# Slot schedule of the attention block in the fused macaron kernel: order of the first group's q and k projections, timing of the second-FFN layer-norm statistics, and ordering for the spread of k

A Trainium2 kernel in raw Bass, reviewed for correctness before it was run.

## The reference

~~~python
import numpy as np
import jax
import jax.numpy as jnp
def _softmax(x, axis=-1):
    return jax.nn.softmax(x, axis=axis)
def _gelu(x):
    return jax.nn.gelu(x, approximate=True)
def _silu(x):
    return jax.nn.silu(x)
def _sigmoid(x):
    return jax.nn.sigmoid(x)
def _layernorm(x, axis=-1, eps=1e-05):
    m = jnp.mean(x, axis=axis, keepdims=True)
    v = jnp.var(x, axis=axis, keepdims=True)
    return (x - m) / jnp.sqrt(v + eps)
def _scatter_add(tgt, idx, src, axis=0):
    return tgt.at[idx].add(src)
def _segment_sum(src, seg, n):
    return jax.ops.segment_sum(src, seg, n)
kernel_name = 'mk_macaron_d1_jaxref_r4_dad05e'
def setup_inputs(seed: int=0):
    np.random.seed(seed)
    _w = jnp.asarray
    def _L0_attn_setup():
        import jax, jax.numpy as jnp
        import numpy as np
        DIM = 512
        HEADS = 16
        HEAD_DIM = DIM // HEADS
        CHUNK = 128
        B, N = (4, 512)
        def _rmsnorm(x, w, eps):
            return x * jax.lax.rsqrt(jnp.mean(x * x, axis=-1, keepdims=True) + eps) * w
        def _weight_quant(w):
            scale = 1.0 / jnp.clip(jnp.mean(jnp.abs(w)), 1e-05, None)
            q = jnp.clip(jnp.round(w * scale), -1.0, 1.0) / scale
            return w + jax.lax.stop_gradient(q - w)
        def _forward(x, qkv_w, qkv_norm_w, proj_w, proj_norm_w, norm_w, s):
            Bb, Nn, C = x.shape
            H, D, T = (HEADS, HEAD_DIM, CHUNK)
            nc = Nn // T
            eps = jnp.finfo(x.dtype).eps
            scale = D ** (-0.5)
            h = _rmsnorm(x, qkv_norm_w, eps)
            qkv = h @ _weight_quant(qkv_w).T
            qkv = qkv.reshape(Bb, Nn, 3, H, D)
            q, k, v = (qkv[:, :, 0], qkv[:, :, 1], qkv[:, :, 2])
            def chunks(t):
                return t.reshape(Bb, nc, T, H, D).transpose(1, 0, 3, 2, 4)
            qc, kc, vc = (chunks(q), chunks(k), chunks(v))
            tt = jnp.arange(T, dtype=x.dtype)
            lam_t = jnp.exp(-s[:, None] * tt)
            lam_rev = jnp.exp(-s[:, None] * (T - tt))
            diff = tt[:, None] - tt[None, :]
            mask = jnp.where(diff >= 0, jnp.exp(-s[:, None, None] * diff), 0.0)
            lam_T = jnp.exp(-s * T)[:, None, None]
            def step(S, qkv_c):
                qi, ki, vi = qkv_c
                scores = jnp.einsum('bhtd,bhsd,hts->bhts', qi, ki, mask)
                intra = jnp.einsum('bhts,bhsd->bhtd', scores, vi)
                cross = jnp.einsum('bhtd,ht,bhde->bhte', qi, lam_t, S)
                o = scale * (intra + cross)
                kv = jnp.einsum('bhtd,ht,bhte->bhde', ki, lam_rev, vi)
                return (lam_T * S + kv, o)
            S0 = jnp.zeros((Bb, H, D, D), x.dtype)
            _, outs = jax.lax.scan(step, S0, (qc, kc, vc))
            out = outs.transpose(1, 0, 3, 2, 4).reshape(Bb, Nn, C)
            out = _rmsnorm(out, norm_w, 1e-06)
            out = _rmsnorm(out, proj_norm_w, eps) @ _weight_quant(proj_w).T
            return out
        key = jax.random.key(seed)
        ks = jax.random.split(key, 3)
        x = jax.random.normal(ks[0], (B, N, DIM), jnp.float32)
        bound = float(1.0 / np.sqrt(DIM))
        qkv_w = jax.random.uniform(ks[1], (3 * DIM, DIM), jnp.float32, -bound, bound)
        proj_w = jax.random.uniform(ks[2], (DIM, DIM), jnp.float32, -bound, bound)
        return {'x': x, 'qkv_w': qkv_w, 'qkv_norm_w': jnp.ones((DIM,), jnp.float32), 'proj_w': proj_w, 'proj_norm_w': jnp.ones((DIM,), jnp.float32), 'norm_w': jnp.ones((DIM,), jnp.float32), 's': jnp.full((HEADS,), 0.02, jnp.float32)}
    _L0_attn_in = _L0_attn_setup()
    def _L0_ffn_setup():
        import jax, jax.numpy as jnp
        import numpy as np
        B, S, D, H = (4, 512, 512, 2048)
        def fwht(x):
            orig_shape = x.shape
            n = orig_shape[-1]
            x = x.reshape(-1, n)
            h = 1
            while h < n:
                xb = x.reshape(-1, n // (2 * h), 2, h)
                a = xb[:, :, 0, :]
                b = xb[:, :, 1, :]
                x = jnp.stack([a + b, a - b], axis=2).reshape(-1, n)
                h *= 2
            scale = jnp.asarray(1.0 / np.sqrt(n), dtype=x.dtype)
            return (x * scale).reshape(orig_shape)
        key = jax.random.key(seed)
        kx, k1, k2, k3 = jax.random.split(key, 4)
        x = jax.random.normal(kx, (B, S, D), dtype=jnp.float32)
        W1 = jax.random.normal(k1, (H, D), dtype=jnp.float32) * (1.0 / np.sqrt(D))
        W2 = jax.random.normal(k2, (D, H), dtype=jnp.float32) * (1.0 / np.sqrt(H))
        W3 = jax.random.normal(k3, (H, D), dtype=jnp.float32) * (1.0 / np.sqrt(D))
        return {'x': x, 'W1': W1, 'W2': W2, 'W3': W3}
    _L0_ffn_in = _L0_ffn_setup()
    _d = {'L0_attn_x': _L0_attn_in['x'], 'L0_attn_qkv_w': _L0_attn_in['qkv_w'], 'L0_attn_qkv_norm_w': _L0_attn_in['qkv_norm_w'], 'L0_attn_proj_w': _L0_attn_in['proj_w'], 'L0_attn_proj_norm_w': _L0_attn_in['proj_norm_w'], 'L0_attn_norm_w': _L0_attn_in['norm_w'], 'L0_attn_s': _L0_attn_in['s'], 'L0_ffn_W1': _L0_ffn_in['W1'], 'L0_ffn_W2': _L0_ffn_in['W2'], 'L0_ffn_W3': _L0_ffn_in['W3']}
    _x0 = _d['L0_attn_x']
    _d['L0_attn_x'] = jax.random.normal(jax.random.fold_in(jax.random.key(seed), 1), (8, 512, 512), dtype=_x0.dtype)
    del _x0
    return _d
def reference(L0_attn_x, L0_attn_qkv_w, L0_attn_qkv_norm_w, L0_attn_proj_w, L0_attn_proj_norm_w, L0_attn_norm_w, L0_attn_s, L0_ffn_W1, L0_ffn_W2, L0_ffn_W3):
    def _L0_attn_ref(x, qkv_w, qkv_norm_w, proj_w, proj_norm_w, norm_w, s):
        import jax, jax.numpy as jnp
        import numpy as np
        DIM = 512
        HEADS = 16
        HEAD_DIM = DIM // HEADS
        CHUNK = 128
        B, N = (4, 512)
        def _rmsnorm(x, w, eps):
            return x * jax.lax.rsqrt(jnp.mean(x * x, axis=-1, keepdims=True) + eps) * w
        def _weight_quant(w):
            scale = 1.0 / jnp.clip(jnp.mean(jnp.abs(w)), 1e-05, None)
            q = jnp.clip(jnp.round(w * scale), -1.0, 1.0) / scale
            return w + jax.lax.stop_gradient(q - w)
        def _forward(x, qkv_w, qkv_norm_w, proj_w, proj_norm_w, norm_w, s):
            Bb, Nn, C = x.shape
            H, D, T = (HEADS, HEAD_DIM, CHUNK)
            nc = Nn // T
            eps = jnp.finfo(x.dtype).eps
            scale = D ** (-0.5)
            h = _rmsnorm(x, qkv_norm_w, eps)
            qkv = h @ _weight_quant(qkv_w).T
            qkv = qkv.reshape(Bb, Nn, 3, H, D)
            q, k, v = (qkv[:, :, 0], qkv[:, :, 1], qkv[:, :, 2])
            def chunks(t):
                return t.reshape(Bb, nc, T, H, D).transpose(1, 0, 3, 2, 4)
            qc, kc, vc = (chunks(q), chunks(k), chunks(v))
            tt = jnp.arange(T, dtype=x.dtype)
            lam_t = jnp.exp(-s[:, None] * tt)
            lam_rev = jnp.exp(-s[:, None] * (T - tt))
            diff = tt[:, None] - tt[None, :]
            mask = jnp.where(diff >= 0, jnp.exp(-s[:, None, None] * diff), 0.0)
            lam_T = jnp.exp(-s * T)[:, None, None]
            def step(S, qkv_c):
                qi, ki, vi = qkv_c
                scores = jnp.einsum('bhtd,bhsd,hts->bhts', qi, ki, mask)
                intra = jnp.einsum('bhts,bhsd->bhtd', scores, vi)
                cross = jnp.einsum('bhtd,ht,bhde->bhte', qi, lam_t, S)
                o = scale * (intra + cross)
                kv = jnp.einsum('bhtd,ht,bhte->bhde', ki, lam_rev, vi)
                return (lam_T * S + kv, o)
            S0 = jnp.zeros((Bb, H, D, D), x.dtype)
            _, outs = jax.lax.scan(step, S0, (qc, kc, vc))
            out = outs.transpose(1, 0, 3, 2, 4).reshape(Bb, Nn, C)
            out = _rmsnorm(out, norm_w, 1e-06)
            out = _rmsnorm(out, proj_norm_w, eps) @ _weight_quant(proj_w).T
            return out
        return _forward(x, qkv_w, qkv_norm_w, proj_w, proj_norm_w, norm_w, s)
    def _L0_ffn_ref(x, W1, W2, W3):
        import jax, jax.numpy as jnp
        import numpy as np
        B, S, D, H = (4, 512, 512, 2048)
        def fwht(x):
            orig_shape = x.shape
            n = orig_shape[-1]
            x = x.reshape(-1, n)
            h = 1
            while h < n:
                xb = x.reshape(-1, n // (2 * h), 2, h)
                a = xb[:, :, 0, :]
                b = xb[:, :, 1, :]
                x = jnp.stack([a + b, a - b], axis=2).reshape(-1, n)
                h *= 2
            scale = jnp.asarray(1.0 / np.sqrt(n), dtype=x.dtype)
            return (x * scale).reshape(orig_shape)
        up_gate = jnp.einsum('bsd,hd->bsh', x, W1)
        up_lin = jnp.einsum('bsd,hd->bsh', x, W3)
        hidden = jax.nn.silu(up_gate) * up_lin
        hidden = fwht(hidden)
        out = jnp.einsum('bsh,dh->bsd', hidden, W2)
        return out
    x = L0_attn_x
    x = x + 0.5 * _L0_ffn_ref(_layernorm(x, axis=-1), L0_ffn_W1, L0_ffn_W2, L0_ffn_W3)
    x = x + _L0_attn_ref(_layernorm(x, axis=-1), L0_attn_qkv_w, L0_attn_qkv_norm_w, L0_attn_proj_w, L0_attn_proj_norm_w, L0_attn_norm_w, L0_attn_s)
    x = x + 0.5 * _L0_ffn_ref(_layernorm(x, axis=-1), L0_ffn_W1, L0_ffn_W2, L0_ffn_W3)
    return x
_drawn_inputs = setup_inputs
def setup_inputs(seed=0):
    import zlib
    import numpy as np
    out = dict(_drawn_inputs(seed))
    spreads = {'L0_attn_qkv_norm_w': (1.0, 0.2),
     'L0_attn_proj_norm_w': (1.0, 0.2),
     'L0_attn_norm_w': (1.0, 0.2),
     'L0_attn_s': (0.019999999552965164, 0.2)}
    factors = {}
    for name, (base, spread) in spreads.items():
        noise = np.random.default_rng([zlib.crc32(name.encode()), seed]).standard_normal(out[name].shape)
        drawn = base * np.exp(spread * noise) if base else spread * noise
        out[name] = jnp.asarray(drawn.astype(out[name].dtype))
    for name, factor in factors.items():
        out[name] = (out[name] * factor).astype(out[name].dtype)
    return out
~~~

## The kernel before

This version failed with a data race:

~~~text
RaceCondition: Single-core race (core 0)
READ(zt) without proper synchronization with prior op WRITE(zt) that updates flipped1 to 96, but this READ only waited on flipped1 >= 80. The prior op is SDMA packets on HWDGE queue of SP (qSPDynamicHW) engines 0,1,2,3,4,5,6,7,8,9,10,11,12,13,14,15 (#169 on engine 0).
Prior Instruction I-366 :  SP DmaTransposeAnt wait:S[ln_lo]>=12 out=[dt.float16@zt_set+384:[[4096, 128], [512, 8], [1, 128]]] in=[dt.float16@cent_set+2048:[[3072, 128], [1, 1024]]] tile_src_rows=16 tile_src_cols=128  update:S[flipped1]+=16
Current Instruction I-16227 :  PE Matmult wait:S[a_free0]>=2 out=[dt.float32@a_bank0_set:[[512, 128], [1, 512]]] in=[dt.float16@zt_set:[[4096, 128], [1, 512]], dt.float16@wqkv_set+512:[[6144, 128], [1, 128]]] start_tensor_calc=True stop_tensor_calc=False tile_size=(128, 128) tile_position=(0, 0) 
~~~

Parts that the change does not touch are left out, as marked.

~~~python
from contextlib import ExitStack
import numpy as np
import concourse.bass as bass
from concourse import mybir
ALU = mybir.AluOpType
ACT = mybir.ActivationFunctionType
AX = mybir.AxisListType
F32 = mybir.dt.float32
F16 = mybir.dt.float16
I32 = mybir.dt.int32
P = 128
EXPONENT = 0x7F800000
LN_EPS = 1e-5
RMS_EPS = float(np.finfo(np.float32).eps)
OUT_NORM_EPS = 1e-6
TINY = 1e-30
X_SCALE = 2.0 ** 11
W_SCALE = 2.0 ** 15
PRE_SCALE = 2.0 ** 14
QKV_SCALE = 2.0 ** 6
SCORE_SCALE = 2.0 ** -20
STATE_SCALE = 2.0 ** -23
def macaron_kernel(nc, x, qkv_w, qkv_norm_w, proj_w, proj_norm_w, norm_w, s, w1, w2, w3, out):
    B, T, D = x.shape
    H = w1.shape[0]
    HEADS = s.shape[0]
    HD = D // HEADS
    TT = T // P
    KT = D // P
    HT = H // P
    HG = P // HD
    GROUPS = HEADS // HG
    QKV_T = 3 * D // P
    PROJ_T = D // P
    QK_SCALE = float(HD) ** -0.5
    STAGES = 4
    FOURTHS = 4
    BUTTERFLIES = HT.bit_length() - 2
    CHUNKS = 4
    TERNS = 4
    assert (D, T, HG, QKV_T, PROJ_T, HT) == (512, 512, 4, 12, 4, 16)
    HID_SCALE = W_SCALE / D / 4
    FAST = 3
    PAIRS = HT // 2
    HALF = T // 2
    COMBOS = 7
    OUTS = 7
    ctx = ExitStack()
    with ctx:
        def sb(name, shape, dt=F32):
            return ctx.enter_context(nc.sbuf_tensor(name, shape, dt))
        def sem(name):
            return ctx.enter_context(nc.semaphore(name))
# ... lines 54 to 100 left out
        BLOCKS = 3
# ... lines 102 to 110 left out
        parts_dram = nc.dram_tensor("parts_dram", [2, 2, P, 2, T], F16, kind="Internal").ap()
        x1_dram = nc.dram_tensor("x1_dram", [B, P, TT, D], F32, kind="Internal").ap()
        x2_dram = nc.dram_tensor("x2_dram", [B, P, TT, D], F32, kind="Internal").ap()
        hid_dram = nc.dram_tensor("hid_dram", [HT, P, 2, T], F16, kind="Internal").ap()
        wproj_dram = nc.dram_tensor("wproj_dram", [P, KT, D], F16, kind="Internal").ap()
        w2_dram = nc.dram_tensor("w2_dram", [PAIRS, P, 2, 3, HALF], F16, kind="Internal").ap()
        norm_dram = nc.dram_tensor("norm_dram", [B, TT, P, 2 * D], F16, kind="Internal").ap()
# ... lines 118 to 127 left out
        state_dram = nc.dram_tensor("state_dram", [2, P, 2, TT - 1, HD], F16, kind="Internal").ap()
        first = sizes["x1"] + sizes["hid"] + sizes["gate"] + sizes["hfull"]
        w2n = work[:, first:first + KT * H].rearrange("p (t h) -> p t h", t=KT)
        wst = work[:, first:first + 16 * D].rearrange("p (r d) -> p r d", r=16)
        early = w2t[:].rearrange("p j a d -> p (j a d)").bitcast(F32)
        n_stage = STAGES * 2 * D
# ... lines 134 to 139 left out
        keep = ([wqkv[:].rearrange("p k d -> p (k d)")[:, 2 * T * i:2 * T * (i + 1)] for i in range(6)]
                + [at["kept"].bitcast(F16)[:, 2 * T * i:2 * T * (i + 1)] for i in range(2)]
                + [at["x1"].bitcast(F16)[:, 2 * T * i:2 * T * (i + 1)] for i in range(4)]
                + [work[:, first + KT * H + T * i:first + KT * H + T * (i + 1)].bitcast(F16) for i in range(2)])
        w2_parts = [v.bitcast(F16).rearrange("p (j a d) -> p j a d", a=2, d=P)
                    for v in (kT[:], at["lam_t"], cent[:, 1], cent[:, 2])]
# ... lines 146 to 165 left out
        small = k_turned_parts[:].rearrange("p a c e -> p (a c e)").bitcast(F32)
        rows = small[:, 0:64].rearrange("p (i j m) -> p i j m", i=2, j=HT)
        row_ss = small[:, 64:96].rearrange("p (j m) -> p j m", j=HT)
        row_sc = small[:, 96:128].rearrange("p (j m) -> p j m", j=HT)
# ... lines 170 to 192 left out
        def bank(name):
            return ctx.enter_context(nc.psum_tensor(name, [P, 512], F32))
# ... lines 195 to 209 left out
        res_done = sem("res_done")
        a_ready = [sem("a_ready0"), sem("a_ready1")]
        a_free = [sem("a_free0"), sem("a_free1")]
        ln_stats, ln_small, ln_veps, ln_rstd = sem("ln_stats"), sem("ln_small"), sem("ln_veps"), sem("ln_rstd")
# ... lines 214 to 249 left out
        ORDER = [("ffn1", 0), ("ffn1", 1), ("ffn1", 2), ("ffn1", 3), ("ffn2", 0), ("ffn1", 4), ("ffn2", 1), ("ffn2", 2),
                 ("ffn1", 5), ("ffn2", 3), ("ffn1", 6), ("ffn2", 4), ("ffn1", 7), ("ffn2", 5), ("ffn2", 6), ("ffn2", 7)]
        PER = 3 * HT
        def add(slots, at, steps):
            slots.setdefault(at, []).extend(steps)
        def feed_forward(n, slots):
# ... lines 256 to 275 left out
            if n == FAST - 1:
                steps += [("w2sums", PAIRS - 1)]
            return steps + ([("back", (batch, 0)), ("back", (batch, 1))] if which == "ffn2" else [])
        def fast_feed_forward(n, slots):
            base = PER * (n - 2)
# ... lines 281 to 283 left out
            for s_half in range(2):
                for p in range(PAIRS):
                    slot = base + (HT + PAIRS) * s_half + 3 * p
                    steps += [("hgate", (s_half, p)), ("w2stream", PAIRS * s_half + p)] + slots.get(slot, []) + [("hlin", (s_half, p))]
                    if which == "ffn2" and not last and p == PAIRS - 1:
                        steps += [("back", (batch, s_half))]
                    if n == FAST and s_half == 0 and p == 0:
                        steps += [("begin", n - 1), ("down", HT - 1)] + [("resid", t) for t in range(TT)] + [("begin", n)]
                    steps += [("hlow", (s_half, p, 0))] + slots.get(slot + 1, []) + [("hlow", (s_half, p, 1))]
                    if last and s_half == 0 and p == 1:
                        steps += [("back", (batch, 0)), ("back", (batch, 1))]
                    if p:
                        steps += [("hdown", (s_half, p - 1))] + slots.get(slot + 2, [])
                    elif s_half:
                        steps += [("hdown", (0, PAIRS - 1)), ("hout", 0), ("resid", 0), ("resid", 1)] + slots.get(slot + 2, [])
                    elif n > FAST:
                        steps += [("begin", n - 1), ("hdown", (1, PAIRS - 1)), ("hout", 1), ("resid", 2), ("resid", 3), ("begin", n)]
                        steps += slots.get(slot + 2, [])
                    else:
                        steps += slots.get(slot + 2, [])
            if last:
                steps += [("hdown", (1, PAIRS - 1)), ("hout", 1), ("resid", 3), ("resid", 2)]
            return steps
        def norm_steps(key):
            return ([[("stat", key)], [("prep", (key, 0))]]
                    + [[("split", (key, t - 1)), ("prep", (key, t))] for t in range(1, TT)] + [[("split", (key, TT - 1))]])
        def attention_slots():
            slots, taken = {}, {}
            def norm(at, key):
                if key[0] in ("ffn1", "qkv"):
                    for t in range(TT):
                        add(slots, at - 2 + t // 2, [("rows", (key, t))])
                for i, steps in enumerate(norm_steps(key)):
                    assert at + i not in taken, (key, at + i, taken[at + i])
                    taken[at + i] = key
                    add(slots, at + i, steps)
            for b in range(B):
                first = FIRST_NORM + PERIOD * b
                if 0 < b < B - 1:
                    add(slots, first - 11, [("fetch", b)])
                norm(first, ("qkv", b))
                heads = [first + 18 + GROUP_PERIOD * g for g in range(GROUPS)]
                for g, at in enumerate(heads):
                    add(slots, at, [("kv", (b, g)), ("score", (b, g, 0)), ("state", (b, g))])
                    add(slots, at + 1, [("sclow", (b, g, 0)), ("statestore", (b, g)), ("statespread", (b, g))])
                    for c in range(1, TT):
                        add(slots, at + 2 * c, [("score", (b, g, c))])
                        add(slots, at + 2 * c + 1, [("sclow", (b, g, c)), ("pv", (b, g, c - 1))])
                    add(slots, at + 9, [("pv", (b, g, TT - 1))])
                for g, at in enumerate(heads):
                    k_at, q_at = (at - 11, at - 4) if g else (at - 9, at - 7)
                    add(slots, k_at, [("k", (b, g))])
                    add(slots, k_at + 1, [("klow", (b, g))])
                    add(slots, q_at, [("q", (b, g))])
                    add(slots, q_at + 1, [("qlow", (b, g))])
                    add(slots, q_at + (2 if g else 3), [("qspread", (b, g))])
                    add(slots, at - 5, [("kspread", (b, g))])
                    add(slots, at - 6 if g else at - 5, [("kturn", (b, g))])
                    add(slots, at - 2, [("kdlow", (b, g))])
                add(slots, heads[0] - 4, [("v", (b, 0)), ("v", (b, 1))])
                add(slots, heads[0] - 3, [("v", (b, 2)), ("v", (b, 3))])
                end = heads[-1] + 9
                add(slots, end + 1, [("projload", b), ("ostat", (b, 0)), ("ostat", (b, 1))])
                add(slots, end + 2, [("ostat", (b, 2)), ("ostat", (b, 3))])
                norm(end + 3, ("o", b))
                for t in range(TT):
                    add(slots, end + 9 + t, [("proj", (b, t))])
                    add(slots, end + 10 + t, [("rows", (("ffn2", b), t))])
                add(slots, end + 9 + TT, [("keep", b)])
                norm(first + PERIOD + 6 if b < B - 1 else end + 9 + TT, ("ffn2", b))
            add(slots, 4, [("early", 3)])
            for at, n in LATE_STORES.items():
                add(slots, at, [("store", n)])
            for at, b in ((19, 3), (109, 4), (253, 5), (353, 6), (470, 7)):
                norm(at, ("ffn1", b))
            for at, b in ((80, 0), (156, 1), (234, 2), (312, 3), (391, 4), (488, 5), (547, 6), (616, 7)):
                for t in range(TT):
                    add(slots, at + t, [("unpark", (b, t))])
            return slots
        FIRST_NORM, PERIOD, GROUP_PERIOD = -13, 78, 12
        LATE_STORES = {3: 1, 103: 3, 150: 4, 195: 5, 339: 8, 483: 11}
        SCALED = [slice(j, j + 1) for j in range(4)] + [slice(j, j + 2) for j in range(4, HT, 2)]
        def chunks_in(j):
            return 16 if j == 0 else 32 * (j // STAGES) + (16 if j % STAGES == 0 else 32)
        def gained(j):
            return 1 + next(n for n, js in enumerate(SCALED) if j < js.stop)
        def scaled(j, m):
            return gained(j) + (1 if j else m)
        def first_steps(slots):
            key = ("ffn1", 0)
            steps = [("begin", 0), ("warm", 28), ("wsum", 0)] + [("rows", (key, t)) for t in range(TT)]
            steps += [("wfirst", 0), ("stat", key), ("wfirst", 1), ("wprep", 0), ("wprep", 1), ("wsum", 1), ("shift", 0)]
            steps += [("prep", (key, t)) for t in (0, 3, 1, 2)] + [("wscale", 1)] + [("turn", (key, t)) for t in range(3)]
            steps += [("wprep", 2), ("turn", (key, 3)), ("wgain", 0), ("wprep", 3), ("wgain", 1), ("wsum", 2)]
            steps += [("wscale", 2), ("wprep", 4), ("wgain", 2)]
            own = {}
            flies = [("fly", (t, st)) for t in range(KT) for st in range(BUTTERFLIES)]
            for t in range(TT):
                add(own, 9 + 2 * t, [("rows", (("ffn1", 1), t))])
            for i, part in enumerate(norm_steps(("ffn1", 1))):
                add(own, 16 + 2 * i, part)
            add(own, 27, [("w2load", 0)])
            for part, at in enumerate((5, 7, 9)):
                add(own, at, [("consts", part)])
            for j in range(HT):
                steps += [("gate", j)]
                if j < HT - 2:
                    steps += [("wprep", 2 * j + 5)]
                if j == 0:
                    steps += [("wsum", 3)]
                if 0 < j < HT - 4:
                    steps += [("wsum", 4 if j == 1 else j + 4)]
                steps += own.get(2 * j, []) + [("lin", j)]
                if j == 1:
                    steps += [("wsum", 5)]
# ... lines 399 to 423 left out
            own = {}
            add(own, 0, [("rows", (("ffn1", 2), t)) for t in range(TT)])
            for i, part in enumerate(norm_steps(("ffn1", 2))):
                add(own, i, part)
# ... lines 428 to 449 left out
        CHUNK_ORDER = (0, 2, 1, 3)
        SAME_HOME = {9: 0, 10: 1, 11: 5, 12: 6, 13: 7, 14: 8, 15: 9}
        SLOTS = attention_slots()
        STEPS = first_steps(SLOTS)
# ... lines 454 to 457 left out
        def bank_use(step, arg):
# ... lines 459 to 462 left out
            if step == "pv":
                return 1, 1
            return {"q": (0, 2), "k": (0, 2), "score": (0, 1), "kv": (1, 1)}.get(step)
        USES, COPIED, NORM, LN_NORM, FETCHED, fills, copies, written = {}, {}, {}, {}, {}, [0, 0], [0, 0], 0
        for step, arg in STEPS:
# ... lines 468 to 481 left out
            elif step == "fetch":
                FETCHED[arg] = written
        def filled(step, arg):
            return USES[step, arg]
        def squares_before(t, scaled):
# ... lines 487 to 523 left out
        def outputs_before(n):
            return sum(1 for which, _ in ORDER[:n] if which == "ffn2")
        def halves_of(n, t):
            return [slice(0, D // 2), slice(D // 2, D)] if n == 2 * B - 1 and t == TT - 1 else [slice(0, D)]
# ... lines 528 to 539 left out
        def _(sp):
# ... lines 541 to 562 left out
            def operand_free(n):
                if n >= 4:
                    sp.wait_ge(l_ready, tiles_before(n - 1))
                    if ORDER[n - 2][0] == "ffn2":
                        sp.wait_ge(y_stored, 16 * outputs_before(n - 1))
            for step, arg in STEPS:
# ... lines 569 to 616 left out
                elif step == "reload":
# ... lines 618 to 628 left out
                    sp.dma_start(second_hid[j], hid_dram[j]).then_inc(hid_back[j], 16)
                elif step == "resid" and f.batch == B - 1 and f.which == "ffn2":
                    for i, cols in enumerate(halves_of(n, arg)):
                        if arg % 2:
# ... lines 633 to 636 left out
                elif step == "store" or (step == "resid" and arg == TT - 1 and n not in LATE_STORES.values()):
                    done = FeedForward(arg) if step == "store" else f
                    sp.wait_ge(res_done, TT * (done.n + 1))
                    if done.which == "ffn2":
                        sp.dma_start(out_tiles[bass.ds(done.batch * TT, TT)].rearrange("t p d -> p t d"), rows_of(done)
                                     ).then_inc(y_stored, 16)
# ... lines 643 to 654 left out
                elif step == "keep":
                    for t in (TT - 2, TT - 1):
                        b, _ = filled("proj", (arg, t))
                        sp.wait_ge(a_free[b], copied("proj", (arg, t), b) + 1)
                    sp.dma_start(x2_dram[arg], x2).then_inc(x2_stored, 16)
# ... lines 660 to 674 left out
                        for parity in range(2):
                            sp.wait_ge(w2_stored[parity], 16 * PAIRS // 2)
                    sp.dma_start(streamed[:, q % 2], w2_dram[q % PAIRS]).then_inc(w2_streamed[q % 2], 16)
                elif step == "projsave":
                    for r in range(TERNS):
                        sp.wait_ge(q_turned[r], 16 * 16 // TERNS)
                    sp.dma_start(wproj_dram, wproj).then_inc(proj_saved, 16)
                elif step == "projload":
                    b, fill = filled("pv", (arg, GROUPS - 1, TT - 1))
                    sp.wait_ge(a_ready[b], fill)
                    sp.wait_ge(proj_saved, 16)
                    sp.dma_start(wproj, wproj_dram).then_inc(proj_loaded, 16)
                elif step == "qlow":
                    ag = arg[0] * GROUPS + arg[1]
                    b, _ = filled("q", arg)
                    sp.wait_ge(a_free[b], copied("q", arg, b) + 2)
                    if ag >= 2:
                        sp.wait_ge(q_moved, 16 * BLOCKS * (ag - 1))
                    sp.dma_start(parts_dram[ag % 2, 0], q_parts[:]).then_inc(q_stored, 16)
                elif step == "klow":
                    ag = arg[0] * GROUPS + arg[1]
                    b, _ = filled("k", arg)
                    sp.wait_ge(a_free[b], copied("k", arg, b) + 2)
                    if ag >= 2:
                        sp.wait_ge(k_moved, 16 * BLOCKS * (ag - 1))
                    sp.dma_start(parts_dram[ag % 2, 1], k_parts[:]).then_inc(k_stored, 16)
                    sp.dma_start_transpose(k_turned_parts[:].rearrange("p a c e -> p (a c) e"),
                                           k_parts[:].rearrange("p a t -> p (a t)")).then_inc(k_turned, 16)
                elif step == "qspread":
                    ag = arg[0] * GROUPS + arg[1]
                    if ag:
                        b, fill = filled("pv", ((ag - 1) // GROUPS, (ag - 1) % GROUPS, TT - 1))
                        sp.wait_ge(a_ready[b], fill)
                        if arg[1] == 0:
                            for t in (TT - 2, TT - 1):
                                b, fill = filled("proj", (arg[0] - 1, t))
                                sp.wait_ge(a_ready[b], fill)
                    else:
                        sp.wait_ge(proj_saved, 16)
                    sp.wait_ge(q_stored, 16 * (ag + 1))
                    for i, part in enumerate((0, 1, 0)):
                        sp.dma_start(qs[HD * i:HD * (i + 1)],
                                     parts_dram[ag % 2, 0, :, part].rearrange("(h p) t -> p h t", h=HG)).then_inc(q_moved, 16)
                elif step == "kspread":
                    ag = arg[0] * GROUPS + arg[1]
                    sp.wait_ge(k_stored, 16 * (ag + 1))
                    for i, part in enumerate((0, 0, 1)):
                        sp.dma_start(ks[HD * i:HD * (i + 1)],
                                     parts_dram[ag % 2, 1, :, part].rearrange("(h p) t -> p h t", h=HG)).then_inc(k_moved, 16)
                elif step == "statestore":
                    ag = arg[0] * GROUPS + arg[1]
                    sp.wait_ge(state_lo, ag + 1)
                    if ag >= 2:
                        sp.wait_ge(state_moved, 16 * BLOCKS * (ag - 1))
                    sp.dma_start(state_dram[ag % 2], state_parts).then_inc(state_stored, 16)
                elif step == "statespread":
                    ag = arg[0] * GROUPS + arg[1]
                    sp.wait_ge(state_stored, 16 * (ag + 1))
                    if ag:
                        b, fill = filled("pv", ((ag - 1) // GROUPS, (ag - 1) % GROUPS, TT - 1))
                        sp.wait_ge(a_ready[b], fill)
                    for i, part in enumerate((0, 0, 1)):
                        sp.dma_start(states[HD * i:HD * (i + 1)],
                                     state_dram[ag % 2, :, part].rearrange("(h p) c e -> p h c e", h=HG)).then_inc(state_moved, 16)
                elif step == "split":
                    key, t = arg
                    sp.wait_ge(ln_lo, TT * (NORM[key] - 1) + (t + 1))
                    turned = halves[:, t % 2].rearrange("p a d -> p (a d)")
                    if key[0] == "ffn2":
                        sp.dma_start(norm_dram[key[1], t], turned).then_inc(flipped[t % 2], 16)
                    else:
                        target = zt
                        if key[0] == "ffn1":
                            target = operand_of(ORDER.index(key))
                            operand_free(ORDER.index(key))
                        sp.dma_start_transpose(token_tile(target, t).rearrange("p a k t -> p (a k) t"), turned
                                               ).then_inc(flipped[t % 2], 16)
                    if key[0] == "o" and key[1] < B - 1:
                        if t == 0:
                            sp.wait_ge(x1_stored, 16 * (key[1] + 1))
                        sp.dma_start(x2[:, t, :], x1_dram[key[1], :, t, :]).then_inc(x1_back[t], 16)
                elif step == "unpark":
                    batch, t = arg
                    sp.wait_ge(flipped[t % 2], flips(("ffn2", batch), t))
                    target = operand_of(ORDER.index(("ffn2", batch)))
                    operand_free(ORDER.index(("ffn2", batch)))
                    sp.dma_start_transpose(token_tile(target, t).rearrange("p a k t -> p (a k) t"), norm_dram[batch, t]
                                           ).then_inc(flipped2[batch % 2], 16)
            sp.wait_ge(y_stored, 16 * (B - 1 + TT + 1))
        @block.gpsimd
        def _(pool):
# ... lines 766 to 852 left out
        def _(act):
# ... lines 854 to 872 left out
            for step, arg in STEPS:
# ... lines 874 to 1008 left out
                elif step == "turn":
                    t = arg[1]
                    b, fill = filled(step, arg)
                    act.wait_ge(a_ready[b], fill)
                    nc.scalar.copy(token_tile(xt, t)[:, 0],
                                   turn_bank[t][:].rearrange("p (k t) -> p k t", k=KT)).then_inc(a_free[b], 1)
                elif step == "q":
                    b, fill = filled(step, arg)
                    act.wait_ge(a_ready[b], fill)
                    ag = arg[0] * GROUPS + arg[1]
                    if ag:
                        act.wait_ge(q_stored, 16 * ag)
                    nc.scalar.mul(q_parts[:, 0, :], a_bank[b][:], QKV_SCALE / X_SCALE).then_inc(a_free[b], 1)
                elif step == "k":
                    b, fill = filled(step, arg)
                    ag = arg[0] * GROUPS + arg[1]
                    act.wait_ge(a_ready[b], fill)
                    if ag:
                        act.wait_ge(k_stored, 16 * ag)
                        act.wait_ge(k_turned, 16 * ag)
                    nc.scalar.mul(k_parts[:, 0, :], a_bank[b][:], QKV_SCALE / X_SCALE).then_inc(a_free[b], 1)
                elif step == "v":
                    batch, t = arg
                    b, fill = filled(step, arg)
                    act.wait_ge(a_ready[b], fill)
                    if t == 0 and batch:
                        act.wait_ge(x2_stored, 16 * batch)
                        act.wait_ge(ln_norm, TT * (NORM["ffn2", batch - 1] + 1))
                    nc.scalar.mul(values(x2)[:, t, :, 0, :],
                                  a_bank[b][:].rearrange("p (g e) -> p g e", g=GROUPS), QKV_SCALE / X_SCALE).then_inc(a_free[b], 1)
                elif step == "kturn":
                    act.wait_ge(kd_f32, arg[0] * GROUPS + arg[1] + 1)
                    nc.scalar.copy(kdec[:, 0, :], kT[:, 0:(TT - 1) * P]).then_inc(kd_hi, 1)
                elif step == "kv":
                    b, fill = filled(step, arg)
                    act.wait_ge(a_ready[b], fill)
                    products = a_bank[b][:, 0:(TT - 1) * P].rearrange("p (c h e) -> p c h e", c=TT - 1, h=HG)
                    for h in range(HG):
# ... lines 1047 to 1055 left out
                elif step == "ostat":
                    a, t = arg
                    b, _ = filled("pv", (a, GROUPS - 1, TT - 1))
                    act.wait_ge(a_free[b], copied("pv", (a, GROUPS - 1, TT - 1), b) + 1)
                    if t == 0:
# ... lines 1061 to 1066 left out
                elif step == "stat" and arg[0] == "o":
                    square_sum(arg[1], TT - 1, 1)
                elif step == "score":
                    c = arg[2]
                    b, _ = filled(step, arg)
                    act.wait_ge(a_free[b], copied(step, arg, b) + 1)
                    nc.scalar.copy(sc[:, c % 2, 0], flow.rearrange("p (h t) -> p h t", h=HG)).then_inc(sc_hi, 1)
        @block.vector
        def _(dve):
# ... lines 1076 to 1090 left out
            for step, arg in STEPS:
# ... lines 1092 to 1119 left out
                elif step == "wgain":
                    js = SCALED[arg]
                    scale, inverse = rows[:, 0, js, :], rows[:, 1, js, :]
                    dve.wait_ge(w_sc, arg + 2)
                    link(nc.vector.tensor_scalar(scale, row_sc[:, js, :], 1.0 / W_SCALE, None, ALU.mult))
# ... lines 1125 to 1134 left out
                elif step == "wtop":
                    dve.wait_ge(w_gain, len(SCALED))
                    link(nc.vector.tensor_tensor(f2[:], rows[:, 1, :, 0], rows[:, 1, :, 1], ALU.mult))
                    nc.vector.tensor_reduce(tops[:, 0:1], f2[:], AX.X, ALU.max)
                    dve.wait_ge(w2_ss, 4 * KT)
# ... lines 1140 to 1299 left out
                elif step == "hout":
# ... lines 1301 to 1310 left out
                    left, right = slice(0, HALF), slice(HALF, D)
                    def evict(rows, cols, bank, added):
                        nc.vector.scalar_tensor_tensor(out=dst[:, rows, cols], in0=bank[:, cols], scalar=ffn_unscale[:],
                                                       in1=added[:, rows, cols], op0=ALU.mult, op1=ALU.add).then_inc(u_done, 1)
                    evict(first_rows, left, p6_p1, src)
                    dve.wait_ge(d_ready, down + 2)
# ... lines 1317 to 1328 left out
                    evict(first_rows, right, p2_p3, dst)
                elif step == "rows":
                    (kind, batch), t = arg
                    if kind == "ffn1":
# ... lines 1333 to 1341 left out
                    else:
                        b, _ = filled("proj", (batch, t))
                        dve.wait_ge(a_free[b], copied("proj", (batch, t), b) + 1)
                    nc.vector.bn_stats(stat[:, t, :], norm_source(arg[0])[:, t, :]).then_inc(ln_stats, 1)
# ... lines 1346 to 1365 left out
                elif step == "ostat":
                    a, t = arg
                    b, _ = filled("pv", (a, GROUPS - 1, TT - 1))
                    dve.wait_ge(a_free[b], copied("pv", (a, GROUPS - 1, TT - 1), b) + 1)
                    dve.wait_ge(o_stats, 2 * TT * a + squares_before(t, 0) + 1)
# ... lines 1371 to 1405 left out
                elif step == "turn":
                    t = arg[1]
                    b, fill = filled(step, arg)
                    dst = token_tile(xt, t)
                    dve.wait_ge(a_ready[b], fill)
                    dve.wait_ge(a_free[b], copied(step, arg, b) + 1)
                    nc.vector.tensor_tensor(dst[:, 1], turn_bank[t][:].rearrange("p (k t) -> p k t", k=KT), dst[:, 0],
# ... lines 1413 to 1421 left out
                elif step == "q":
                    b, fill = filled(step, arg)
                    dve.wait_ge(a_ready[b], fill)
                    dve.wait_ge(a_free[b], copied(step, arg, b) + 1)
                    nc.vector.scalar_tensor_tensor(out=q_parts[:, 1, :], in0=a_bank[b][:], scalar=QKV_SCALE / X_SCALE,
                                                   in1=q_parts[:, 0, :], op0=ALU.mult, op1=ALU.subtract).then_inc(a_free[b], 1)
                elif step == "k":
                    b, fill = filled(step, arg)
                    dve.wait_ge(a_ready[b], fill)
                    dve.wait_ge(a_free[b], copied(step, arg, b) + 1)
                    nc.vector.scalar_tensor_tensor(out=k_parts[:, 1, :], in0=a_bank[b][:], scalar=QKV_SCALE / X_SCALE,
                                                   in1=k_parts[:, 0, :], op0=ALU.mult, op1=ALU.subtract).then_inc(a_free[b], 1)
                elif step == "v":
                    t = arg[1]
                    b, fill = filled(step, arg)
                    dve.wait_ge(a_ready[b], fill)
                    dve.wait_ge(a_free[b], copied(step, arg, b) + 1)
                    v = values(x2)[:, t]
# ... lines 1440 to 1457 left out
                elif step == "score":
                    a, g, c = arg
                    n_sc = TT * (a * GROUPS + g) + c
                    b, fill = filled(step, arg)
                    dve.wait_ge(a_ready[b], fill)
                    if n_sc:
                        dve.wait_ge(sc_lo, n_sc)
# ... lines 1465 to 1486 left out
                elif step == "pv":
                    a, g, c = arg
                    b, fill = filled(step, arg)
                    dve.wait_ge(a_ready[b], fill)
                    turns = a_bank[b][:].rearrange("p (r e) -> p r e", r=4)
                    o = x2[:, c, P * g:P * (g + 1)]
# ... lines 1493 to 1503 left out
                elif step == "proj":
                    a, t = arg
                    b, fill = filled(step, arg)
                    dve.wait_ge(a_ready[b], fill)
                    added = x1 if a == B - 1 else x2
                    if added is x2:
# ... lines 1510 to 1514 left out
        def _(pe):
# ... lines 1516 to 1522 left out
            for step, arg in STEPS:
# ... lines 1524 to 1653 left out
                elif step == "turn":
# ... lines 1655 to 1660 left out
                    for k in range(KT):
                        ins = nc.tensor.transpose(turn_bank[t][:, P * k:P * (k + 1)], first_cent[:, t, P * k:P * (k + 1)], ident)
                    ins.then_inc(a_ready[b], 1)
                elif step == "v":
                    t = arg[1]
                    b = take(step, arg)
                    for k in range(KT):
                        for part in range(2):
                            ins = nc.tensor.matmul(a_bank[b][:], zt[:, part, k, P * t:P * (t + 1)], wqkv[:, k, 2 * D:3 * D],
                                                   start=(k == 0 and part == 0), stop=(k == KT - 1 and part == 1))
                    ins.then_inc(a_ready[b], 1)
                elif step in ("q", "k"):
                    a, g = arg
                    b = take(step, arg)
                    if step == "q" and g == 0:
# ... lines 1676 to 1678 left out
                        for tokens, t_last in ((slice(0, 3 * P), (1, 2)), (slice(3 * P, T), (3,))):
                            for t in t_last:
                                pe.wait_ge(flipped[t % 2], flips(("qkv", a), t))
                            for k in range(KT):
                                for part in range(2):
                                    ins = nc.tensor.matmul(a_bank[b][:, tokens], wqkv[:, k, 0:P], zt[:, part, k, tokens],
                                                           start=(k == 0 and part == 0), stop=(k == KT - 1 and part == 1))
                        ins.then_inc(a_ready[b], 1)
                        continue
                    col = "qk".index(step) * D + P * g
                    for k in range(KT):
                        for part in range(2):
                            ins = nc.tensor.matmul(a_bank[b][:], wqkv[:, k, col:col + P], zt[:, part, k, :],
                                                   start=(k == 0 and part == 0), stop=(k == KT - 1 and part == 1))
                    ins.then_inc(a_ready[b], 1)
                elif step == "score":
                    a, g, c = arg
# ... lines 1696 to 1699 left out
                    for h in range(HG):
                        ins = nc.tensor.matmul(a_bank[b][:, P * h:P * (h + 1)], ks[0:BLOCKS * HD, h, P * c:P * (c + 1)],
                                               qs[0:BLOCKS * HD, h, P * c:P * (c + 1)], start=True, stop=True)
                    ins.then_inc(a_ready[b], 1)
                elif step == "kv":
                    a, g = arg
# ... lines 1706 to 1710 left out
                    for c in range(TT - 1):
                        for kp, vp in ((0, 0), (0, 1), (1, 0)):
                            ins = nc.tensor.matmul(a_bank[b][:, P * c:P * (c + 1)], kdec[:, kp, P * c:P * (c + 1)],
                                                   v[:, c, g, vp, :], start=(kp == vp), stop=(kp == 1))
                    ins.then_inc(a_ready[b], 1)
                elif step == "pv":
                    a, g, c = arg
# ... lines 1718 to 1723 left out
                    for h in range(HG):
# ... lines 1725 to 1729 left out
                        if c:
                            ins = nc.tensor.matmul(turns[:, 0, cols], qs[0:BLOCKS * HD, h, P * c:P * (c + 1)],
                                                   states[0:BLOCKS * HD, h, c - 1, :], start=False, stop=True, skip_group_check=True)
                    ins.then_inc(a_ready[b], 1)
                elif step == "proj":
                    a, t = arg
# ... lines 1736 to 1738 left out
                    for k in range(KT):
                        for part in range(2):
                            ins = nc.tensor.matmul(a_bank[b][:], zt[:, part, k, P * t:P * (t + 1)], wproj[:, k, :],
                                                   start=(k == 0 and part == 0), stop=(k == KT - 1 and part == 1))
                    ins.then_inc(a_ready[b], 1)
_INS = ["L0_attn_x", "L0_attn_qkv_w", "L0_attn_qkv_norm_w", "L0_attn_proj_w", "L0_attn_proj_norm_w", "L0_attn_norm_w",
        "L0_attn_s", "L0_ffn_W1", "L0_ffn_W2", "L0_ffn_W3"]
def kernel(**inputs):
# ... lines 1747 to 1752 left out
    for name in _INS:
        a = _np.ascontiguousarray(inputs[name])
        arrays[f"in_{name}_dram"] = a
        args.append(nc.dram_tensor(f"in_{name}_dram", a.shape, _mybir.dt.from_np(a.dtype), kind="ExternalInput").ap())
    args.append(nc.dram_tensor("out_0_dram", inputs["L0_attn_x"].shape, _mybir.dt.float32, kind="ExternalOutput").ap())
# ... lines 1758 to 1760 left out
~~~

## The change

The kernel interleaves the attention steps of eight batches with the feed-forward matmuls by giving each step a slot. This version issues group 0's q projection ahead of its k projection, so the step that waits for the transposed activations comes first, and it moves the dependent k turn one slot later. The statistics of the second feed-forward norm move to just before that norm, behind the next batch's qkv norm, so the shared statistics tile serves one norm at a time. Refilling `ks` now waits for the last score matmul of the previous group.

~~~diff
--- before.py
+++ after.py
@@ -330,16 +330,16 @@
                         add(slots, at + 2 * c, [("score", (b, g, c))])
                         add(slots, at + 2 * c + 1, [("sclow", (b, g, c)), ("pv", (b, g, c - 1))])
                     add(slots, at + 9, [("pv", (b, g, TT - 1))])
                 for g, at in enumerate(heads):
-                    k_at, q_at = (at - 11, at - 4) if g else (at - 9, at - 7)
+                    k_at, q_at = (at - 11, at - 4) if g else (at - 7, at - 9)
                     add(slots, k_at, [("k", (b, g))])
                     add(slots, k_at + 1, [("klow", (b, g))])
                     add(slots, q_at, [("q", (b, g))])
                     add(slots, q_at + 1, [("qlow", (b, g))])
                     add(slots, q_at + (2 if g else 3), [("qspread", (b, g))])
                     add(slots, at - 5, [("kspread", (b, g))])
-                    add(slots, at - 6 if g else at - 5, [("kturn", (b, g))])
+                    add(slots, at - 6 if g else at - 4, [("kturn", (b, g))])
                     add(slots, at - 2, [("kdlow", (b, g))])
                 add(slots, heads[0] - 4, [("v", (b, 0)), ("v", (b, 1))])
                 add(slots, heads[0] - 3, [("v", (b, 2)), ("v", (b, 3))])
                 end = heads[-1] + 9
@@ -347,11 +347,13 @@
                 add(slots, end + 2, [("ostat", (b, 2)), ("ostat", (b, 3))])
                 norm(end + 3, ("o", b))
                 for t in range(TT):
                     add(slots, end + 9 + t, [("proj", (b, t))])
-                    add(slots, end + 10 + t, [("rows", (("ffn2", b), t))])
                 add(slots, end + 9 + TT, [("keep", b)])
-                norm(first + PERIOD + 6 if b < B - 1 else end + 9 + TT, ("ffn2", b))
+                out_norm = first + PERIOD + 6 if b < B - 1 else end + 10 + TT
+                for t in range(TT):
+                    add(slots, out_norm - 5 + t if b < B - 1 else end + 10 + t, [("rows", (("ffn2", b), t))])
+                norm(out_norm, ("ffn2", b))
             add(slots, 4, [("early", 3)])
             for at, n in LATE_STORES.items():
                 add(slots, at, [("store", n)])
             for at, b in ((19, 3), (109, 4), (253, 5), (353, 6), (470, 7)):
@@ -716,8 +718,11 @@
                         sp.dma_start(qs[HD * i:HD * (i + 1)],
                                      parts_dram[ag % 2, 0, :, part].rearrange("(h p) t -> p h t", h=HG)).then_inc(q_moved, 16)
                 elif step == "kspread":
                     ag = arg[0] * GROUPS + arg[1]
+                    if ag:
+                        b, fill = filled("score", ((ag - 1) // GROUPS, (ag - 1) % GROUPS, TT - 1))
+                        sp.wait_ge(a_ready[b], fill)
                     sp.wait_ge(k_stored, 16 * (ag + 1))
                     for i, part in enumerate((0, 0, 1)):
                         sp.dma_start(ks[HD * i:HD * (i + 1)],
                                      parts_dram[ag % 2, 1, :, part].rearrange("(h p) t -> p h t", h=HG)).then_inc(k_moved, 16)
~~~

## The check

The check is the build for the chip, then a run in the instruction-level simulator with its race detector on. The run must end, and the outputs must be finite and agree with the reference within bounds. The ways it can end:

A. it passes
B. a data race: two accesses to the same memory (SBUF, PSUM or DRAM) that nothing orders, a PSUM bank conflict among them
C. a semaphore race: a wait that different increments can meet, or an increment or clear that is not ordered with a wait and can change what the wait sees
D. deadlock or hang: instructions wait on each other for ever, whether the build finds the cycle, the simulator stops, or the run times out
E. NaN or inf turns up in an output or on the way
F. wrong values: finite, but they differ from the reference by more than the check allows
G. a read of memory that was never written or still holds another tile's data, or an access out of bounds
H. the build refuses the kernel: no space, an operand or instruction that the hardware rules do not allow, or a check of the builder such as low-precision accumulation
I. the chip stops the program with an error

## The review, before the run

**The reported race.** Only the branch `if step == "q" and g == 0` waits on `flipped` among PE's q, k and v steps. The old order put k at `at - 9` and q at `at - 7`, so k read all 512 columns of `zt` after seeing only `flipped1 >= 80`. Now q is at `at - 9` and k at `at - 7`. PE waits for tiles 1 and 2, then tile 3, before any k or v matmul, and PE order covers the rest. The last qkv split is at `first + 5` and q is at `first + 9`. The two token ranges of q form two closed accumulation groups in one bank, which is safe.

**Group 0 chain.** With `at = first + 18`:
- q is at -9, qlow at -8 and k at -7.
- klow and then qspread are at -6, kspread at -5, kturn at -4, kdlow at -2 and kv at 0.
- Each producer precedes its consumer on every engine. SP never waits on kturn, so no cycle appears here.

**`ks`.** For g >= 1, kspread sits at `heads[g-1] + 7` and the last score of the previous group at `+6`. `k_stored` comes from a k issued at `+1`, so it orders nothing against scores 1 to 3. The new `a_ready` wait on score `TT - 1` closes that. The score precedes it in step order, so SP can be satisfied.

**Other attention buffers.**
- `qs` and `states`: both refills wait for the previous group's last pv. `qs` also waits for the previous batch's proj.
- `k_parts`: ACT waits for `k_stored` and `k_turned`.
- `k_turned_parts`: SP waits for DVE's k copy, which follows the previous kturn in DVE order.
- `kdec`: ACT's kv step, with its `a_ready` wait, precedes the next kturn copy.
- `parts_dram`: two slots, guarded by `q_moved` and `k_moved`.

**Statistics tile.** The old ffn2 rows at `first + 73..76` met the next qkv rows at `first + 76, 77`, although the qkv `stat` at `first + 78` precedes the ffn2 one at `first + 84`. Now the ffn2 rows are at `first + 79..82`. For b = 0, qkv rows are at 63 and 64, stat at 65, ffn2 rows at 66 to 69, and stat at 71. The same pattern holds for every batch. The ffn1 norms at 19, 109, 253, 353 and 470 fall in none of these windows. The last batch has rows at 606 to 609, stat at 610, splits at 612 to 615 and unpark from 616. The `taken` assertion has no collision.

**`x2`.** No step in the shown code writes it between proj (`first + 72..75`) and the next v at `first + 92`. ACT's v waits for `x2_stored` and for `ln_norm` of the previous ffn2 norm, so the later bn_stats and prep reads are covered.

**`zt` reuse.** The qkv splits of the next batch follow `keep`, where SP waits for the proj evictions. The "o" splits follow SP waits on q copies that come after v in PE order.

**Counts.** `flips` fits the tool message: norm index 3, tile 3 gives 96. `a_ready` and `a_free` targets come from step order, so the swap renumbers them consistently.

**Numerics.** Arithmetic is unchanged; only order moved.

**Least trust.** The first batch's qspread moves from slot 1 to slot -1 and q from -2 to -4. The qspread step waits on `proj_saved`, which SP itself produces in `projsave`. If `projsave`, or a weight turn that q needs, came later in the omitted schedule of the second feed-forward, SP would block on itself. The q-first wait code suggests this order was the intended one. The schedule after slot -4 was not reached by the earlier failing run, so an alias among the omitted views could also surface as a race.

Chances: A 60, B 17, C 2, D 10, E 2, F 6, G 1, H 2, I 0.

Forecast: A

## The result

The version passed the check.

## Why

**The reported race.** The message names a PE matmul that reads 512 columns of `zt` against `wqkv_set+512`. In the q/k branch `col = "qk".index(step) * D + P * g`, so offset 512 is k of group 0. The write not fully waited for is at `zt_set+384`, token tile 3, issued on `S[ln_lo]>=12`. From `TT * (NORM[key] - 1) + (t + 1)` with t = 3 this gives norm index 3. Index 0 (ffn1 batch 0) uses the turn steps and flips nothing. Indices 1, 2 and 3 (ffn1 batches 1 and 2, then qkv batch 0) each add 32 to `flipped1`, which gives 96.

Only `if step == "q" and g == 0:` has the shown waits `pe.wait_ge(flipped[t % 2], flips(("qkv", a), t))`. The old slots were k at `at - 9` and q at `at - 7`, so k ran before those waits. The new pair `(at - 7, at - 9)` puts q first. PE runs in order, so k and the v steps at `heads[0] - 4` and `- 3` inherit the waits. Swapping back would again put k ahead of those waits (not run in this version).

**The chain behind q.** With `at` the head of group 0: klow is at -6, qspread at -6 after it in list order, kspread at -5, kturn at -4, kdlow at -2 and the kv and score steps at 0. The margin of klow over kspread is one slot. Had k moved two slots later still, klow would sit at -4, and SP at kspread would wait for `k_stored` at `16 * (ag + 1)`, an increment that SP itself issues only afterwards. That would block for ever (not run). Kturn moved with k, but at -5 it would still have followed klow. The move gives slack and was not needed for order by the lines shown.

**`ks`.** For g of 1 or more, kspread is at `heads[g-1] + 7` and the old group's scores are at +0, +2, +4 and +6. The k behind `k_stored` is at +1, so that wait covers only score 0. The new `a_ready` wait on score `TT - 1` orders the refill after all the reads. Without it, kspread's own waits order nothing against the last three scores. The earlier run was reported for `zt` only, so this race was not shown.

**The statistics.** `bn_stats(stat[:, t, :], ...)` carries no norm index, so the tile is shared. The old ffn2 rows were at first + 73 to 76, the next qkv rows at 76 and 77, and the ffn2 stat at 84. By these slots the ffn2 norm would have found qkv statistics: finite, wrong values (not run; the lines of the stat step are left out). Now the qkv stat is at 78, its last prep at 82, the ffn2 rows at 79 to 82 and the ffn2 stat at 84. For the last batch, rows at 606 to 609 precede the stat at 610, and its last split at 615 precedes unpark at 616.

**`x2` during the later rows.** The next v is at first + 92, and ACT waits for `x2_stored` and for `ln_norm` of the earlier ffn2 norm.

**`proj_saved`.** For batch 0, qspread moved from slot 1 to slot -1. The run ended, so SP does not block there. The place of `projsave` in the schedule is not in the printed lines.

**Not settled.** One run passed with all the parts together. No run leaves out just one of the `ks` wait, the moved rows and the kturn shift, so their necessity rests on reading. That the aliases of `kT` and `k_turned_parts` are guarded rests on the pass alone.

## On a chip

The Trainium skill's page on DMA says that two transposing streams in flight together can silently corrupt both outputs. The DMA transposes printed here are all issued from SP, which is one stream, but the code of the other queues is partly left out. No run on a chip is shown.

## The review in hindsight

The forecast was right. The deciding step was "Only the branch `if step == "q" and g == 0` waits on `flipped`", followed by the new slots, which place that branch ahead of every other reader of the batch's qkv activations in `zt`. The `ks` count, with the refill at +7 against the last score at +6, together with the new `a_ready` wait, closed the second suspicion.

One sentence is loose: "Arithmetic is unchanged; only order moved." By the review's own slot numbers, the old order let the qkv rows overwrite the statistics that the ffn2 norm reads at first + 84. There the order decides the numbers, so by that reading the move repairs a fault of values as well as a schedule (not run).

The doubt about `projsave` was fairly kept open, since its place in the schedule is left out; the pass closed it. The remark that the earlier run had not reached the schedule after slot -4 goes beyond the message, since the engines advance separately and the message does not show how far the engines other than PE had run.

## What to carry to other kernels

When one step carries the wait for data that several later steps read, list every reader and check that the carrier comes first on that engine; moving steps in a schedule can break this without touching a semaphore line. When a buffer is refilled, check that the wait covers the last reader of the old contents, since a wait for the new data's source may cover only an early one. When two users share a small scratch tile, write down the slots of each user's fill and read, check that they do not interleave, and check that a wait or an explicit drain orders them.
